# A change to a kernel

A Trainium2 kernel in raw Bass. Each change is traced through the code before it is run; then its result is given, and at the end why.

## The inputs

From the reference program:

~~~python
kernel_name = 'mk_xattn_ffn_d1_seqx_r8_e0f634'
~~~

The reference program's inputs, by name, type and shape:

~~~text
x: float32 [128, 64, 128]
ctx_1024: float32 [128, 64, 128]
mask_BxS2_bf0: bool [128, 64]
L0_xattn_Wq: float32 [128, 1024]
L0_xattn_Wk: float32 [128, 1024]
L0_xattn_Wv: float32 [128, 1024]
L0_xattn_Wo: float32 [1024, 128]
L0_xattn_bo: float32 [128]
L0_ffn_w_gate: float32 [512, 128]
L0_ffn_w_up: float32 [512, 128]
L0_ffn_w_down: float32 [128, 512]
~~~

## The kernel

This version passes the check below.

~~~python
import math
from contextlib import ExitStack
import numpy as np
import concourse.bass as bass
from concourse import mybir
F32 = mybir.dt.float32
F32R = mybir.dt.float32r
BF16 = mybir.dt.bfloat16
U8 = mybir.dt.uint8
ALU = mybir.AluOpType
ACT = mybir.ActivationFunctionType
AX = mybir.AxisListType.X
P = 128
FLT_MAX = float(np.finfo(np.float32).max)
ROUND = 1.5 * 2.0**23
EPS_LN = 1e-5
EPS_Q = 1e-5
QMAX = 127.0
def build(nc, x, ctx, mask, wq, wk, wv, wo, bo, w_gate, w_up, w_down, ident, causal, chooser, out):
    B, S, D = x.shape
    INNER = wq.shape[1]
    DH = 64
    H = INNER // DH
    HP = H // 2
    F = w_gate.shape[0]
    FB = F // P
    PAIRS = B * S // P
    GP = 4
    GROUPS = PAIRS // GP
    BODY = 2 * GP
    BODIES = PAIRS // BODY
    BANK = 512
    SCALE = DH ** -0.5
    assert D == P and 2 * S == P and H == 16 and PAIRS % BODY == 0 and F == BANK
    tok = lambda a: a.rearrange("b s d -> (b s) d").rearrange("(g q p) d -> g p q d", q=GP, p=P)
    x_g, ctx_g, out_g = tok(x), tok(ctx), tok(out)
    with ExitStack() as es:
        sb = lambda name, shape, dt=F32: es.enter_context(nc.sbuf_tensor(name, shape, dt))
        sem = lambda name: es.enter_context(nc.semaphore(name))
        ps = lambda name, n: es.enter_context(nc.psum_tensor(name, [P, n * BANK], F32))
        ps_s = ps("ps_s", 2)
        ps_kv = ps("ps_kv", 2)
        ps_a = ps("ps_a", 1)
        ps_b = ps("ps_b", 1)
        ps_g = ps("ps_g", 1)
        ps_u = ps("ps_u", 1)
        ps_x = ps_u[:, 0:P]
        id_sb = sb("id_sb", [P, P])
        causal_sb = sb("causal_sb", [P, S])
        bo_sb = sb("bo_sb", [P, D])
        m_hi = sb("m_hi", [P, 2, HP, D], F32R)
        m_lo = sb("m_lo", [P, 2, HP, D], F32R)
        n_hi = sb("n_hi", [P, 2, HP, D], F32R)
        n_lo = sb("n_lo", [P, 2, HP, D], F32R)
        wg_t = sb("wg_t", [P, F], BF16)
        wu_t = sb("wu_t", [P, F], BF16)
        wd_t = sb("wd_t", [P, FB, D], BF16)
        ws = sb("ws", [P, 3])
        ws_rec = sb("ws_rec", [P, 3])
        ws_half = sb("ws_half", [P, 1])
        neg_half = sb("neg_half", [P, 1])
        neg_round = sb("neg_round", [P, 1])
        bias_sb = sb("bias_sb", [P, PAIRS, S])
        ctx_in = [sb(f"ctx_in{i}", [P, GP, D]) for i in range(2)]
        x_in = [sb(f"x_in{i}", [P, GP, D]) for i in range(2)]
        x_res = [sb(f"x_res{i}", [P, GP, D]) for i in range(2)]
        xn = [sb(f"xn{i}", [P, GP, D]) for i in range(2)]
        xn_t = [sb(f"xn_t{i}", [P, GP * P]) for i in range(2)]
        ct_hi = [sb(f"ct_hi{i}", [P, GP * P], F32R) for i in range(2)]
        ct_lo = [sb(f"ct_lo{i}", [P, GP * P], F32R) for i in range(2)]
        kp = [sb(f"kp{i}", [P, H, GP * P]) for i in range(2)]
        x1 = [sb(f"x1_{i}", [P, GP, D]) for i in range(2)]
        vp = [sb(f"vp{i}", [P, 2, HP, D]) for i in range(2)]
        prob = [sb(f"prob{i}", [P, H, S]) for i in range(2)]
        prob_t = sb("prob_t", [P, HP, P])
        row_max = [sb(f"row_max{i}", [P, H]) for i in range(2)]
        row_sum = sb("row_sum", [P, H])
        row_rec = [sb(f"row_rec{i}", [P, H]) for i in range(2)]
        st1, mv1, ve1, rs1 = sb("st1", [P, 6]), sb("mv1", [P, 2]), sb("ve1", [P, 1]), sb("rs1", [P, 1])
        st2, mv2, ve2, rs2 = sb("st2", [P, 6]), sb("mv2", [P, 2]), sb("ve2", [P, 1]), sb("rs2", [P, 1])
        xn2 = sb("xn2", [P, D])
        xq = sb("xq", [P, D])
        xq_t = sb("xq_t", [P, P], BF16)
        amax2, clip2, qs2 = sb("amax2", [P, 1]), sb("clip2", [P, 1]), sb("qs2", [P, 1])
        g_half = sb("g_half", [P, 4])
        h_scale = sb("h_scale", [P, 4])
        o_scale = sb("o_scale", [P, 4])
        tanh_sb = sb("tanh_sb", [P, F])
        gated = sb("gated", [P, F])
        hid = sb("hid", [P, F])
        hid_q = sb("hid_q", [P, F])
        hid_b = sb("hid_b", [P, F], BF16)
        hid_t = sb("hid_t", [P, FB, P], BF16)
        amax3, clip3, rec3, qs3 = (sb(n, [P, 1]) for n in ("amax3", "clip3", "rec3", "qs3"))
        scratch = kp[1][:, :, :].rearrange("p a b -> p (a b)")
        cut = lambda i, n=1024: scratch[:, i * 1024:i * 1024 + n]
        w_raw = [cut(0), cut(1), cut(2)]
        w_t = [cut(3 + i).rearrange("p (a d) -> p a d", d=D) for i in range(3)]
        wo_sb = cut(6).rearrange("p (a d) -> p a d", d=D)
        f_raw = vp[1][:, :, :, :].rearrange("p b a e -> p (b a e)")[:, 0:3 * F].rearrange("p (w f) -> p w f", w=3)
        tern = [hid, hid_q, gated]
        ones_sb = xn2
        f_sum = row_sum
        spare = kp[0][0:2, :, :].rearrange("p a b -> p (a b)")
        mask_bf = spare[:, 2048:4096].bitcast(BF16)
        mask_u8 = spare[:, 4096:5120].bitcast(U8)
        choose_f = sb("choose_f", [2, P])
        choose = sb("choose", [2, P], BF16)
        wqkv_in = [sem(f"w{n}_in") for n in "kqv"]
        wo_in, ffn_in, id_in, mask_in, small_in, bo_in = (sem(n) for n in (
            "wo_in", "ffn_in", "id_in", "mask_in", "small_in", "bo_in"))
        ctx_loaded = [sem(f"ctx_loaded{i}") for i in range(2)]
        x_loaded = [sem(f"x_loaded{i}") for i in range(2)]
        xres_loaded = [sem(f"xres_loaded{i}") for i in range(2)]
        stored = [sem(f"stored{i}") for i in range(2)]
        const_set, absum_done, mean_ready, mean_done, tern_step = (sem(n) for n in (
            "const_set", "absum_done", "mean_ready", "mean_done", "tern_step"))
        wt_ready, wt_evac, tern_t, tern_evac = (sem(n) for n in (
            "wt_ready", "wt_evac", "tern_t", "tern_evac"))
        m_ready, m_hi_done, m_lo_done, n_ready, n_hi_done, n_lo_done = (sem(n) for n in (
            "m_ready", "m_hi_done", "m_lo_done", "n_ready", "n_hi_done", "n_lo_done"))
        mask_step, maskrow_ready, bias_done = sem("mask_step"), sem("maskrow_ready"), sem("bias_done")
        ctxt_ready, xnt_ready, k_ready, v_ready, scores_ready = (sem(n) for n in (
            "ctxt_ready", "xnt_ready", "k_ready", "v_ready", "scores_ready"))
        pt_ready, attn_ready, xqt_ready, gate_ready, up_ready, ht_moved, down_ready = (sem(n) for n in (
            "pt_ready", "attn_ready", "xqt_ready", "gate_ready", "up_ready", "ht_moved", "down_ready"))
        ctxt_evac, xnt_evac, k_evac, v_evac, pt_evac, xqt_evac, exp_done, tanh_done = (sem(n) for n in (
            "ctxt_evac", "xnt_evac", "k_evac", "v_evac", "pt_evac", "xqt_evac", "exp_done", "tanh_done"))
        ctlo_ready, biased, max_done, sum_step, ln1_step, xn_ready = (sem(n) for n in (
            "ctlo_ready", "biased", "max_done", "sum_step", "ln1_step", "xn_ready"))
        x1_done, ln2_step, xq_ready, h_step, hq_ready, hb_ready, x2_done = (sem(n) for n in (
            "x1_done", "ln2_step", "xq_ready", "h_step", "hq_ready", "hb_ready", "x2_done"))
        shifted, normed, rstd1_done, rstd2_done, xres_ready = (sem(n) for n in (
            "shifted", "normed", "rstd1_done", "rstd2_done", "xres_ready"))
        HEADS_BY_PARITY = [*range(0, H, 2), *range(1, H, 2)]
        LN1_STEPS, LN2_STEPS, H_STEPS = 3, 9, 7
        def live(it, c, back=0):
            return not isinstance(it, int) or 0 <= BODY * it + c - back < PAIRS
        def group_ahead(it, c, n):
            return not isinstance(it, int) or 2 * it + c // GP + n < GROUPS
        def first(it, c):
            return isinstance(it, int) and it == 0 and c == 0
        def v_bank(it, c, u):
            return (2, 0, 0, 2)[u] if group_ahead(it, c, 1) else (2, 0, 1, 3)[u]
        def slots(slot, tail):
            for it in range(BODIES):
                for c in range(BODY):
                    slot(it, c)
            for c in range(BODY, BODY + tail):
                slot(BODIES - 1, c)
        block = es.enter_context(nc.Block())
        @block.sync
        def _(sp):
            sp.dma_start(mask_u8.rearrange("b (p j) -> b p j", j=S),
                         mask.rearrange("(p b) j -> b p j", b=2)).then_inc(mask_in, 16)
            sp.dma_start(causal_sb[:], causal).then_inc(small_in, 16)
            sp.dma_start(choose_f[:], chooser).then_inc(small_in, 16)
            sp.dma_start(id_sb[:], ident).then_inc(id_in, 16)
            for w, src in enumerate((wk, wq, wv)):
                sp.dma_start(w_raw[w], src).then_inc(wqkv_in[w], 16)
            sp.dma_start(x_in[0][:], x_g[0]).then_inc(x_loaded[0], 16)
            sp.dma_start(ctx_in[0][:], ctx_g[0]).then_inc(ctx_loaded[0], 16)
            for w, t in enumerate((w_gate, w_up)):
                sp.dma_start(f_raw[:, w, :].rearrange("p (a d) -> p a d", d=D),
                             t.rearrange("(a p) d -> p a d", p=P)).then_inc(ffn_in, 16)
            sp.dma_start(f_raw[:, 2, :], w_down).then_inc(ffn_in, 16)
            sp.dma_start(wo_sb, wo.rearrange("(a p) e -> p a e", p=P)).then_inc(wo_in, 16)
            sp.dma_start(bo_sb[:], bo.rearrange("(o d) -> o d", o=1).broadcast_to([P, D])).then_inc(bo_in, 16)
            sp.dma_start(x_in[1][:], x_g[1]).then_inc(x_loaded[1], 16)
            sp.dma_start(ctx_in[1][:], ctx_g[1]).then_inc(ctx_loaded[1], 16)
            sp.dma_start(x_res[0][:], x_g[0]).then_inc(xres_loaded[0], 16)
            def load_inputs(g):
                par = g % 2
                sp.wait_ge(xn_ready, GP * (g - 2) + GP)
                sp.dma_start(x_in[par][:], x_g[g]).then_inc(x_loaded[par], 16)
                sp.wait_ge(ctxt_ready, g - 1)
                sp.dma_start(ctx_in[par][:], ctx_g[g]).then_inc(ctx_loaded[par], 16)
            def slot(it, c):
                s = BODY * it + c
                g, q, par = 2 * it + c // GP, c % GP, c // GP % 2
                if q == 3 and g > 0 and live(it, c):
                    sp.wait_ge(x2_done, GP * g)
                    sp.dma_start(out_g[g - 1], x1[1 - par][:]).then_inc(stored[1 - par], 16)
                if live(it, c, 3):
                    sp.wait_ge(hb_ready, s - 2)
                    if live(it, c, 4):
                        sp.wait_ge(down_ready, s - 3)
                    sp.dma_start_transpose(hid_t[:, :, :], hid_b[:, :]).then_inc(ht_moved, 16)
                if q == 1 and live(it, c) and group_ahead(it, c, 1):
                    if g:
                        sp.wait_ge(x1_done, GP * g)
                    sp.dma_start(x_res[1 - par][:], x_g[g + 1]).then_inc(xres_loaded[1 - par], 16)
                if q == 2 and live(it, c) and group_ahead(it, c, 3):
                    load_inputs(g + 3)
            load_inputs(2)
            slots(slot, 3)
            sp.wait_ge(x2_done, PAIRS - 1)
            sp.dma_start(out_g[GROUPS - 1][:, 0:GP - 1, :], x1[1][:, 0:GP - 1, :]).then_inc(stored[1], 16)
            sp.wait_ge(x2_done, PAIRS)
            sp.dma_start(out_g[GROUPS - 1][:, GP - 1, :], x1[1][:, GP - 1, :]).then_inc(stored[1], 16)
            sp.wait_ge(stored[0], 16 * BODIES)
            sp.wait_ge(stored[1], 16 * (BODIES + 1))
        @block.tensor
        def _(pe):
            mm = nc.tensor.matmul
            banks = [ps_s[:, 0:BANK], ps_s[:, BANK:], ps_kv[:, 0:BANK], ps_kv[:, BANK:],
                     ps_a[:, :], ps_b[:, :], ps_g[:, :], ps_u[:, :]]
            pe.wait_ge(mask_step, 2)
            for k in range(8):
                mm(banks[k], choose[:], mask_bf[:, k * BANK:(k + 1) * BANK],
                   start=True, stop=True).then_inc(maskrow_ready, 1)
            def transpose_ctx(par, dst):
                for k in range(GP):
                    t = nc.tensor.transpose(dst[:, k * P:(k + 1) * P], ctx_in[par][:, k, :], id_sb[:])
                t.then_inc(ctxt_ready, 1)
            def transpose_weights(w):
                pe.wait_ge(wqkv_in[w], 16)
                for half in range(2):
                    pe.wait_ge(bias_done, 2 * w + half + 1)
                    for k in range(4):
                        a = 4 * half + k
                        t = nc.tensor.transpose(banks[2 * w + half][:, k * P:(k + 1) * P],
                                                w_raw[w][:, a * P:(a + 1) * P], id_sb[:])
                    t.then_inc(wt_ready, 1)
            pe.wait_ge(id_in, 16)
            transpose_weights(0)
            transpose_weights(1)
            pe.wait_ge(ctx_loaded[0], 16)
            pe.wait_ge(bias_done, 7)
            transpose_ctx(0, ps_g)
            transpose_weights(2)
            pe.wait_ge(wt_evac, 4)
            for par in range(2):
                r = slice(DH * par, DH * par + DH)
                for half in range(2):
                    for k in range(4):
                        a = 4 * half + k
                        t = mm(banks[2 * par + half][:, k * P:(k + 1) * P], w_t[0][r, a, :], w_t[1][r, a, :],
                               start=True, stop=True)
                    t.then_inc(m_ready, 1)
            def transpose_x(par):
                for k in range(GP):
                    t = nc.tensor.transpose(ps_a[:, k * P:(k + 1) * P], xn[par][:, k, :], id_sb[:])
                t.then_inc(xnt_ready, 1)
            def k_unit(h, par, dst):
                hi, lo = m_hi[:, h % 2, h // 2, :], m_lo[:, h % 2, h // 2, :]
                mm(dst, hi, ct_hi[par][:], start=True, stop=False)
                mm(dst, hi, ct_lo[par][:], start=False, stop=False)
                mm(dst, lo, ct_hi[par][:], start=False, stop=True).then_inc(k_ready, 1)
            pe.wait_ge(ctlo_ready, 1)
            pe.wait_ge(bias_done, 8)
            for n, h in enumerate(HEADS_BY_PARITY):
                if n % 4 == 0:
                    pe.wait_ge(m_lo_done, n // 4 + 1)
                elif n == 3:
                    pe.wait_ge(m_lo_done, 2)
                if n == 4:
                    pe.wait_ge(wt_evac, 6)
                    pe.wait_ge(xn_ready, GP)
                    transpose_x(0)
                if n == 8:
                    pe.wait_ge(absum_done, 3)
                    pe.wait_ge(const_set, 3)
                    mm(ps_kv[:, 0:3], ones_sb[:], f_sum[:, 0:3], start=True, stop=True).then_inc(mean_ready, 1)
                if n == 12:
                    pe.wait_ge(ctx_loaded[1], 16)
                    transpose_ctx(1, ps_b)
                    pe.wait_ge(xn_ready, 2 * GP)
                    pe.wait_ge(xnt_evac, 1)
                    transpose_x(1)
                if n >= 4:
                    pe.wait_ge(k_evac, n - 3)
                k_unit(h, 0, banks[(6, 7, 0, 1)[n % 4]])
            def rest_of_setup():
                def transpose_ternary(w, dst):
                    pe.wait_ge(tern_step, 3 * w + 3)
                    for k in range(4):
                        t = nc.tensor.transpose(dst[:, k * P:(k + 1) * P], tern[w][:, k * P:(k + 1) * P], id_sb[:])
                    t.then_inc(tern_t, 1)
                pe.wait_ge(m_lo_done, 4)
                for w in range(2):
                    transpose_ternary(w, banks[2 + w])
                pe.wait_ge(wo_in, 16)
                pe.wait_ge(k_evac, H)
                for par in range(2):
                    r = slice(DH * par, DH * par + DH)
                    for half in range(2):
                        if par == 1:
                            pe.wait_ge(ctlo_ready, 2)
                            pe.wait_ge(xnt_evac, 2)
                        for k in range(4):
                            a = 4 * half + k
                            t = mm(banks[(6, 4)[par] + half][:, k * P:(k + 1) * P], w_t[2][r, a, :], wo_sb[r, a, :],
                                   start=True, stop=True)
                        t.then_inc(n_ready, 1)
                pe.wait_ge(tern_evac, 2)
                transpose_ternary(2, banks[3])
            def slot(it, c):
                s = BODY * it + c
                g, q, par = 2 * it + c // GP, c % GP, c // GP % 2
                def v_quarter(u):
                    v_dst = banks[v_bank(it, c, u)]
                    if live(it, c):
                        if first(it, c):
                            pe.wait_ge(n_lo_done, u + 1)
                        if u == 0 and live(it, c, 1):
                            pe.wait_ge(v_evac, 8 * s)
                        elif u == 1:
                            pe.wait_ge(biased, s + 1)
                        elif u and group_ahead(it, c, 1):
                            pe.wait_ge(v_evac, 8 * s + (4, 2)[u == 3])
                        h2, half = u // 2, u % 2
                        hi, lo = (w[:, h2, 4 * half:4 * half + 4, :].rearrange("p a e -> p (a e)") for w in (n_hi, n_lo))
                        cols = slice(q * P, q * P + P)
                        mm(v_dst, ct_hi[par][:, cols], hi, start=True, stop=False)
                        mm(v_dst, ct_hi[par][:, cols], lo, start=False, stop=False)
                        mm(v_dst, ct_lo[par][:, cols], hi, start=False, stop=True).then_inc(v_ready, 1)
                def k_quarter(u):
                    k_dst = banks[3] if u in (0, 3) else banks[1]
                    if live(it, c) and group_ahead(it, c, 1):
                        if first(it, c) and u == 0:
                            pe.wait_ge(tern_evac, 3)
                        if u != 1:
                            pe.wait_ge(k_evac, 16 + 4 * s + (0, None, 2, 1)[u])
                        k_unit(4 * q + u, 1 - par, k_dst)
                if live(it, c):
                    if q == 0:
                        pe.wait_ge(k_evac, 16 * g + 16)
                        pe.wait_ge(xnt_evac, g + 1)
                    if first(it, c):
                        pe.wait_ge(mean_done, 1)
                    if live(it, c, 1):
                        pe.wait_ge(v_evac, 8 * s - 2)
                        if not isinstance(it, int) or group_ahead(it, c - 1, 1):
                            pe.wait_ge(k_evac, 16 + 4 * s - 1)
                    for half in range(2):
                        for b in range(2):
                            cols = slice(q * P + b * S, q * P + b * S + S)
                            t = mm(ps_s[b * S:(b + 1) * S, half * BANK:(half + 1) * BANK], xn_t[par][:, cols],
                                   kp[par][:, half * 8:half * 8 + 8, cols], start=True, stop=True)
                    t.then_inc(scores_ready, 1)
                if first(it, c):
                    rest_of_setup()
                early = q == 0 and group_ahead(it, c, 1)
                if early:
                    v_quarter(0)
                if live(it, c, 2):
                    if live(it, c, 3):
                        pe.wait_ge(h_step, H_STEPS * (s - 3) + 2)
                    pe.wait_ge(xq_ready, s - 1)
                    nc.tensor.transpose(ps_x, xq[:], id_sb[:]).then_inc(xqt_ready, 1)
                if live(it, c) and q == 0 and group_ahead(it, c, 1):
                    pe.wait_ge(ctlo_ready, g + 2)
                    pe.wait_ge(xnt_evac, g + 2)
                def prob_transposes(half, dst):
                    for k in range(4):
                        a = 4 * half + k
                        t = nc.tensor.transpose(
                            dst[:, k * P:(k + 1) * P],
                            prob[(c - 1) % 2][:, 2 * a:2 * a + 2, :].rearrange("p h j -> p (h j)"), id_sb[:])
                    t.then_inc(pt_ready, 1)
                if live(it, c, 1):
                    pe.wait_ge(normed, 2 * s - 1)
                    if live(it, c, 2):
                        pe.wait_ge(x1_done, s - 1)
                    prob_transposes(0, ps_a)
                if live(it, c, 2):
                    pe.wait_ge(xqt_evac, s - 1)
                    mm(ps_g[:, :], xq_t[:], wg_t[:], start=True, stop=True).then_inc(gate_ready, 1)
                    mm(ps_u[:, :], xq_t[:], wu_t[:], start=True, stop=True).then_inc(up_ready, 1)
                if not early:
                    v_quarter(0)
                if live(it, c, 1):
                    pe.wait_ge(normed, 2 * s)
                    prob_transposes(1, ps_b)
                k_quarter(0)
                if live(it, c, 3):
                    pe.wait_ge(ht_moved, 16 * (s - 2))
                    if live(it, c, 1):
                        pe.wait_ge(pt_evac, 2 * s - 1)
                    for k in range(FB):
                        t = mm(ps_a[:, D:2 * D], hid_t[:, k, :], wd_t[:, k, :], start=(k == 0), stop=(k == FB - 1))
                    t.then_inc(down_ready, 1)
                v_quarter(1)
                k_quarter(1)
                if live(it, c, 1):
                    pe.wait_ge(pt_evac, 2 * s)
                    pe.wait_ge(v_evac, 8 * s)
                    if live(it, c, 3):
                        pe.wait_ge(x2_done, s - 2)
                    for a in range(HP):
                        for b in range(2):
                            t = mm(ps_a[b * S:(b + 1) * S, 0:D], prob_t[:, a, b * S:(b + 1) * S],
                                   vp[(c - 1) % 2][:, b, a, :], start=(a == 0), stop=(a == HP - 1))
                    t.then_inc(attn_ready, 1)
                v_quarter(2)
                k_quarter(2)
                k_quarter(3)
                v_quarter(3)
                if live(it, c) and q == GP - 1 and group_ahead(it, c, 2):
                    pe.wait_ge(ctx_loaded[par], 16 * (it + 2))
                    pe.wait_ge(xn_ready, GP * g + 3 * GP)
                    pe.wait_ge(x1_done, s)
                    transpose_ctx(par, ps_b)
                    transpose_x(par)
            slots(slot, 3)
        @block.scalar
        def _(act):
            copy = lambda dst, src, **kw: nc.scalar.activation(dst, src, ACT.Copy, **kw)
            banks = [ps_s[:, 0:BANK], ps_s[:, BANK:], ps_kv[:, 0:BANK], ps_kv[:, BANK:],
                     ps_a[:, :], ps_b[:, :], ps_g[:, :], ps_u[:, :]]
            flat = lambda t: t.rearrange("p a d -> p (a d)")
            def take_ctx(par, g, src=ps_b):
                act.wait_ge(ctxt_ready, g + 1)
                copy(ct_hi[par][:], src[:, :]).then_inc(ctxt_evac, 1)
            def take_weights(w):
                for half in range(2):
                    act.wait_ge(wt_ready, 2 * w + half + 1)
                    copy(flat(w_t[w][:, 4 * half:4 * half + 4, :]), banks[2 * w + half]).then_inc(wt_evac, 1)
            take_weights(0)
            take_weights(1)
            take_ctx(0, 0, ps_g)
            take_weights(2)
            for k in range(4):
                act.wait_ge(m_ready, k + 1)
                copy(flat(m_hi[:, k // 2, 4 * (k % 2):4 * (k % 2) + 4, :]), banks[k], scale=SCALE).then_inc(m_hi_done, 1)
            def take_x(par, g):
                act.wait_ge(xnt_ready, g + 1)
                copy(xn_t[par][:], ps_a[:, :]).then_inc(xnt_evac, 1)
            def take_k(par, h, n, bank):
                act.wait_ge(k_ready, n)
                copy(kp[par][:, h, :], banks[bank]).then_inc(k_evac, 1)
            for n, h in enumerate(HEADS_BY_PARITY):
                if n == 4:
                    take_x(0, 0)
                if n == 12:
                    take_ctx(1, 1)
                    take_x(1, 1)
                take_k(0, h, n + 1, (6, 7, 0, 1)[n % 4])
            def rest_of_setup():
                def take_ternary(w, dst):
                    act.wait_ge(tern_t, w + 1)
                    copy(dst, banks[(2, 3, 3)[w]]).then_inc(tern_evac, 1)
                take_ternary(0, wg_t[:, :])
                take_ternary(1, wu_t[:, :])
                for k in range(4):
                    act.wait_ge(n_ready, k + 1)
                    copy(flat(n_hi[:, k // 2, 4 * (k % 2):4 * (k % 2) + 4, :]),
                         banks[(6, 7, 4, 5)[k]]).then_inc(n_hi_done, 1)
                exponential(0, 0)
                take_ternary(2, flat(wd_t[:, :, :]))
            def exponential(s, c):
                act.wait_ge(shifted, s + 1)
                nc.scalar.activation(prob[c % 2][:], prob[c % 2][:], ACT.Exp).then_inc(exp_done, 1)
            def slot(it, c):
                s = BODY * it + c
                g, q, par = 2 * it + c // GP, c % GP, c // GP % 2
                def take_v(u):
                    if live(it, c):
                        h2, half = u // 2, u % 2
                        act.wait_ge(v_ready, 4 * s + u + 1)
                        for b in range(2):
                            copy(flat(vp[c % 2][h2 * S:(h2 + 1) * S, b, 4 * half:4 * half + 4, :]),
                                 banks[v_bank(it, c, u)][b * S:(b + 1) * S, :]).then_inc(v_evac, 1)
                def take_k_quarter(u):
                    if live(it, c) and group_ahead(it, c, 1):
                        take_k(1 - par, 4 * q + u, 16 + 4 * s + u + 1, (3, 1, 1, 3)[u])
                def take_probs(half, src):
                    if live(it, c, 1):
                        act.wait_ge(pt_ready, 2 * s - 1 + half)
                        copy(flat(prob_t[:, 4 * half:4 * half + 4, :]), src[:, :]).then_inc(pt_evac, 1)
                if first(it, c):
                    rest_of_setup()
                if live(it, c, 2):
                    act.wait_ge(xqt_ready, s - 1)
                    copy(xq_t[:], ps_x, bias=-ROUND).then_inc(xqt_evac, 1)
                take_probs(0, ps_a)
                if live(it, c, 2):
                    act.wait_ge(gate_ready, s - 1)
                    act.wait_ge(ln2_step, LN2_STEPS * (s - 1))
                    nc.scalar.activation(tanh_sb[:], ps_g[:, :], ACT.Tanh,
                                         scale=g_half[:, (c - 2) % 4:(c - 2) % 4 + 1]).then_inc(tanh_done, 1)
                if group_ahead(it, c, 1):
                    take_v(0)
                    take_probs(1, ps_b)
                else:
                    take_probs(1, ps_b)
                    take_v(0)
                take_k_quarter(0)
                take_v(1)
                if live(it, c) and not first(it, c):
                    exponential(s, c)
                take_k_quarter(1)
                take_v(2)
                take_k_quarter(2)
                take_k_quarter(3)
                take_v(3)
                if live(it, c) and q == GP - 1 and group_ahead(it, c, 2):
                    take_ctx(par, g + 2)
                    take_x(par, g + 2)
            slots(slot, 3)
        @block.vector
        def _(dve):
            v = nc.vector
            v.memset(ones_sb[:], 1.0).then_inc(const_set, 1)
            v.memset(neg_half[:], -0.5).then_inc(const_set, 1)
            v.memset(neg_round[:], -ROUND).then_inc(const_set, 1)
            banks = [ps_s[:, 0:BANK], ps_s[:, BANK:], ps_kv[:, 0:BANK], ps_kv[:, BANK:],
                     ps_a[:, :], ps_b[:, :], ps_g[:, :], ps_u[:, :]]
            flat = lambda t: t.rearrange("p a d -> p (a d)")
            dve.wait_ge(mask_in, 16)
            v.tensor_copy(mask_bf, mask_u8).then_inc(mask_step, 1)
            dve.wait_ge(small_in, 32)
            v.tensor_copy(choose[:], choose_f[:]).then_inc(mask_step, 1)
            for k in range(8):
                dve.wait_ge(maskrow_ready, k + 1)
                n = BANK // S
                v.scalar_tensor_tensor(bias_sb[:, k * n:(k + 1) * n, :],
                                       banks[k].rearrange("p (n j) -> p n j", j=S), -FLT_MAX,
                                       causal_sb[:].rearrange("p (o j) -> p o j", o=1).broadcast_to([P, n, S]),
                                       ALU.mult, ALU.min).then_inc(bias_done, 1)
            def ln1_stats(par, q, t, first):
                if first is not None:
                    dve.wait_ge(x_loaded[par], first)
                v.bn_stats(st1[:], x_in[par][:, q, :]).then_inc(ln1_step, 1)
            def ln1_aggregate(t):
                v.bn_aggr(mv1[:], st1[:]).then_inc(ln1_step, 1)
                dve.wait_ge(ln1_step, LN1_STEPS * t + 2)
                v.tensor_scalar(ve1[:], mv1[:, 1:2], EPS_LN, None, ALU.add).then_inc(ln1_step, 1)
            def ln1_apply(par, q, t):
                dve.wait_ge(rstd1_done, t + 1)
                v.tensor_scalar(xn[par][:, q, :], x_in[par][:, q, :], mv1[:, 0:1], rs1[:],
                                ALU.subtract, ALU.mult).then_inc(xn_ready, 1)
            def split_ctx(par, g, src=ps_b):
                dve.wait_ge(ctxt_evac, g + 1)
                v.tensor_tensor(ct_lo[par][:], src[:, :], ct_hi[par][:].bitcast(F32), ALU.subtract).then_inc(ctlo_ready, 1)
            def low_part(dst, src, hi, factor, done):
                v.scalar_tensor_tensor(flat(dst), src, factor, flat(hi).bitcast(F32),
                                       ALU.mult, ALU.subtract).then_inc(done, 1)
            def m_low(k):
                dve.wait_ge(m_hi_done, k + 1)
                half = slice(4 * (k % 2), 4 * (k % 2) + 4)
                low_part(m_lo[:, k // 2, half, :], banks[k], m_hi[:, k // 2, half, :], SCALE, m_lo_done)
            def first_ln1(par, q, meanwhile=None):
                t = GP * par + q
                ln1_stats(par, q, t, 16 if q == 0 else None)
                dve.wait_ge(ln1_step, LN1_STEPS * t + 1)
                ln1_aggregate(t)
                if meanwhile is not None:
                    m_low(meanwhile)
                ln1_apply(par, q, t)
            for q in range(GP):
                if q == 2:
                    split_ctx(0, 0, ps_g)
                first_ln1(0, q, (None, None, 0, 1)[q])
            m_low(2)
            m_low(3)
            dve.wait_ge(ffn_in, 48)
            for w in range(3):
                v.tensor_reduce(f_sum[:, w:w + 1], f_raw[:, w, :], AX, ALU.add,
                                apply_absolute_value=True).then_inc(absum_done, 1)
            for q in range(GP):
                first_ln1(1, q)
            dve.wait_ge(mean_ready, 1)
            v.tensor_scalar(ws[:], ps_kv[:, 0:3], 1.0 / (F * D), EPS_Q, ALU.mult, ALU.max).then_inc(mean_done, 1)
            dve.wait_ge(mean_done, 1)
            v.reciprocal(ws_rec[:], ws[:]).then_inc(mean_done, 1)
            v.tensor_scalar(ws_half[:], ws[:, 0:1], 0.5, None, ALU.mult).then_inc(mean_done, 1)
            dve.wait_ge(mean_done, 3)
            for w in range(3):
                v.tensor_scalar(tern[w][:], f_raw[:, w, :], ws_rec[:, w:w + 1], ROUND,
                                ALU.mult, ALU.add).then_inc(tern_step, 1)
                dve.wait_ge(tern_step, 3 * w + 1)
                v.tensor_scalar(tern[w][:], tern[w][:], ROUND, 1.0, ALU.subtract, ALU.min).then_inc(tern_step, 1)
                dve.wait_ge(tern_step, 3 * w + 2)
                v.tensor_scalar(tern[w][:], tern[w][:], -1.0, None, ALU.max).then_inc(tern_step, 1)
            split_ctx(1, 1)
            def rest_of_setup():
                for k in range(4):
                    dve.wait_ge(n_hi_done, k + 1)
                    half = slice(4 * (k % 2), 4 * (k % 2) + 4)
                    low_part(n_lo[:, k // 2, half, :], banks[(6, 7, 4, 5)[k]], n_hi[:, k // 2, half, :], 1.0, n_lo_done)
            def slot(it, c):
                s = BODY * it + c
                g, q, par = 2 * it + c // GP, c % GP, c // GP % 2
                if live(it, c) and q == 0 and group_ahead(it, c, 1) and not first(it, c):
                    split_ctx(1 - par, g + 1)
                if live(it, c):
                    dve.wait_ge(scores_ready, s + 1)
                    pair_bias = bias_sb[:, s:s + 1, :] if isinstance(it, int) else bias_sb[:, bass.ds(s, 1), :]
                    v.tensor_tensor(prob[c % 2][:], ps_s[:, :].rearrange("p (h j) -> p h j", j=S),
                                    pair_bias.broadcast_to([P, H, S]), ALU.add).then_inc(biased, 1)
                    dve.wait_ge(biased, s + 1)
                    v.tensor_reduce(row_max[c % 2][:], prob[c % 2][:], AX, ALU.max).then_inc(max_done, 1)
                if first(it, c):
                    rest_of_setup()
                ffn, ahead = live(it, c, 2), live(it, c) and group_ahead(it, c, 2)
                kf, f = (c - 2) % 4, H_STEPS * (s - 2)
                if ahead:
                    ln1_stats(par, q, s + BODY, 16 * (it + 2) if q == 0 else None)
                    dve.wait_ge(ln1_step, LN1_STEPS * (s + BODY) + 1)
                if ffn:
                    dve.wait_ge(tanh_done, s - 1)
                    v.scalar_tensor_tensor(gated[:], tanh_sb[:], 1.0, ps_g[:, :], ALU.add, ALU.mult).then_inc(h_step, 1)
                if ahead:
                    ln1_aggregate(s + BODY)
                if live(it, c, 3):
                    dve.wait_ge(h_step, H_STEPS * (s - 2))
                    dve.wait_ge(down_ready, s - 2)
                    d = (c - 3) % BODY
                    o = x1[d // GP][:, d % GP, :]
                    v.scalar_tensor_tensor(o, ps_a[:, D:2 * D], o_scale[:, d % 4:d % 4 + 1], o,
                                           ALU.mult, ALU.add).then_inc(x2_done, 1)
                if ffn:
                    dve.wait_ge(h_step, f + 1)
                    dve.wait_ge(up_ready, s - 1)
                    v.tensor_tensor(hid[:], gated[:], ps_u[:, :], ALU.mult).then_inc(h_step, 1)
                if ffn:
                    dve.wait_ge(h_step, f + 2)
                    v.tensor_reduce(amax3[:], hid[:], AX, ALU.max, apply_absolute_value=True).then_inc(h_step, 1)
                    dve.wait_ge(h_step, f + 3)
                    v.tensor_scalar(clip3[:], amax3[:], h_scale[:, kf:kf + 1], EPS_Q, ALU.mult, ALU.max).then_inc(h_step, 1)
                    dve.wait_ge(h_step, f + 4)
                    v.reciprocal(rec3[:], clip3[:]).then_inc(h_step, 1)
                    dve.wait_ge(h_step, f + 5)
                    v.tensor_scalar(qs3[:], rec3[:], h_scale[:, kf:kf + 1], QMAX, ALU.mult, ALU.mult).then_inc(h_step, 1)
                if ahead:
                    ln1_apply(par, q, s + BODY)
                if ffn:
                    dve.wait_ge(h_step, f + 6)
                    if live(it, c, 3):
                        dve.wait_ge(hb_ready, s - 2)
                    v.tensor_scalar(hid_q[:], hid[:], qs3[:], ROUND, ALU.mult, ALU.add).then_inc(hq_ready, 1)
                if live(it, c, 1):
                    d = (c - 1) % BODY
                    kn, n = d % 4, LN2_STEPS * (s - 1)
                    x1_d = x1[d // GP][:, kn, :]
                    if kn == 0:
                        if isinstance(it, int):
                            gd = (s - 1) // GP
                            dve.wait_ge(xres_ready, gd + 1)
                            if gd >= 2:
                                dve.wait_ge(stored[gd % 2], 16 * (gd // 2))
                        else:
                            dve.wait_ge(xres_ready, 2 * it + d // GP + 1)
                            dve.wait_ge(stored[d // GP], 16 * it)
                    dve.wait_ge(attn_ready, s)
                    v.tensor_tensor(x1_d, ps_a[:, 0:D], x_res[d // GP][:, kn, :], ALU.add).then_inc(x1_done, 1)
                    dve.wait_ge(x1_done, s)
                    v.bn_stats(st2[:], x1_d).then_inc(ln2_step, 1)
                    dve.wait_ge(ln2_step, n + 1)
                if ffn:
                    v.tensor_scalar(o_scale[:, kf:kf + 1], clip3[:], ws[:, 2:3], 1.0 / QMAX,
                                    ALU.mult, ALU.mult).then_inc(h_step, 1)
                if live(it, c, 1):
                    v.bn_aggr(mv2[:], st2[:]).then_inc(ln2_step, 1)
                    dve.wait_ge(ln2_step, n + 2)
                    v.tensor_scalar(ve2[:], mv2[:, 1:2], EPS_LN, None, ALU.add).then_inc(ln2_step, 1)
                if live(it, c):
                    dve.wait_ge(exp_done, s + 1)
                    v.tensor_reduce(row_sum[:], prob[c % 2][:], AX, ALU.add).then_inc(sum_step, 1)
                    dve.wait_ge(sum_step, 2 * s + 1)
                    v.reciprocal(row_rec[c % 2][:], row_sum[:]).then_inc(sum_step, 1)
                if live(it, c, 1):
                    dve.wait_ge(rstd2_done, s)
                    v.tensor_scalar(xn2[:], x1_d, mv2[:, 0:1], rs2[:], ALU.subtract, ALU.mult).then_inc(ln2_step, 1)
                    dve.wait_ge(ln2_step, n + 4)
                    v.tensor_reduce(amax2[:], xn2[:], AX, ALU.max, apply_absolute_value=True).then_inc(ln2_step, 1)
                    dve.wait_ge(ln2_step, n + 5)
                    v.tensor_scalar(clip2[:], amax2[:], EPS_Q, 1.0 / QMAX, ALU.max, ALU.mult).then_inc(ln2_step, 1)
                    dve.wait_ge(ln2_step, n + 6)
                    v.reciprocal(qs2[:], clip2[:]).then_inc(ln2_step, 1)
                    v.tensor_scalar(g_half[:, kn:kn + 1], clip2[:], ws_half[:], None, ALU.mult).then_inc(ln2_step, 1)
                    dve.wait_ge(ln2_step, n + 7)
                    if ffn:
                        dve.wait_ge(xqt_ready, s - 1)
                    v.tensor_scalar(xq[:], xn2[:], qs2[:], ROUND, ALU.mult, ALU.add).then_inc(xq_ready, 1)
                    dve.wait_ge(ln2_step, n + 8)
                    v.tensor_scalar(h_scale[:, kn:kn + 1], g_half[:, kn:kn + 1], clip2[:], ws[:, 1:2],
                                    ALU.mult, ALU.mult).then_inc(ln2_step, 1)
            slots(slot, 3)
        @block.gpsimd
        def _(pool):
            p = nc.gpsimd
            def rstd(dst, src, done):
                p.tensor_tensor(dst[:], src[:], neg_half[:], ALU.pow).then_inc(done, 1)
            def residual(par, g, loaded):
                pool.wait_ge(xres_loaded[par], loaded)
                p.tensor_tensor(x_res[par][:], x_res[par][:],
                                bo_sb[:].rearrange("p (o d) -> p o d", o=1).broadcast_to([P, GP, D]),
                                ALU.add).then_inc(xres_ready, 1)
            pool.wait_ge(const_set, 3)
            for t in range(2 * GP):
                pool.wait_ge(ln1_step, LN1_STEPS * (t + 1))
                rstd(rs1, ve1, rstd1_done)
            pool.wait_ge(bo_in, 16)
            def slot(it, c):
                s = BODY * it + c
                q, par = c % GP, c // GP % 2
                rows = lambda t: t[:].rearrange("p (h o) -> p h o", o=1).broadcast_to([P, H, S])
                if live(it, c) and q == 0:
                    residual(par, 2 * it + par, 16 * (it + 1))
                if live(it, c):
                    pool.wait_ge(max_done, s + 1)
                    p.tensor_tensor(prob[c % 2][:], prob[c % 2][:], rows(row_max[c % 2]),
                                    ALU.subtract).then_inc(shifted, 1)
                if live(it, c) and group_ahead(it, c, 2):
                    pool.wait_ge(ln1_step, LN1_STEPS * (s + BODY + 1))
                    rstd(rs1, ve1, rstd1_done)
                if live(it, c, 2):
                    pool.wait_ge(hq_ready, s - 1)
                    if live(it, c, 3):
                        pool.wait_ge(ht_moved, 16 * (s - 2))
                    p.tensor_tensor(hid_b[:], hid_q[:], neg_round[:].broadcast_to([P, F]), ALU.add).then_inc(hb_ready, 1)
                if live(it, c, 1):
                    pool.wait_ge(ln2_step, LN2_STEPS * (s - 1) + 3)
                    rstd(rs2, ve2, rstd2_done)
                if live(it, c):
                    pool.wait_ge(sum_step, 2 * s + 2)
                    for half in range(2):
                        heads = slice(8 * half, 8 * half + 8)
                        p.tensor_tensor(prob[c % 2][:, heads, :], prob[c % 2][:, heads, :],
                                        rows(row_rec[c % 2])[:, heads, :], ALU.mult).then_inc(normed, 1)
            slots(slot, 3)
_INS = ["x", "ctx_1024", "mask_BxS2_bf0", "L0_xattn_Wq", "L0_xattn_Wk", "L0_xattn_Wv", "L0_xattn_Wo",
        "L0_xattn_bo", "L0_ffn_w_gate", "L0_ffn_w_up", "L0_ffn_w_down"]
def kernel(**inputs):
    import concourse.bacc as bacc
    from concourse.bass_utils import run_bass_kernel_spmd
    nc = bacc.Bacc("TRN2", target_bir_lowering=False, num_devices=1)
    arrays, args = {}, []
    for name in _INS:
        a = np.ascontiguousarray(inputs[name])
        arrays[f"in_{name}"] = a
    S = inputs["x"].shape[1]
    i, j = np.arange(P)[:, None] % S, np.arange(S)[None, :]
    arrays["c_ident"] = np.eye(P, dtype=np.float32)
    arrays["c_causal"] = np.where(j > i, -FLT_MAX, 0.0).astype(np.float32)
    arrays["c_chooser"] = (np.arange(P)[None, :] // S == np.arange(2)[:, None]).astype(np.float32)
    for name, a in arrays.items():
        args.append(nc.dram_tensor(name, a.shape, mybir.dt.from_np(a.dtype), kind="ExternalInput").ap())
    out = nc.dram_tensor("out", inputs["x"].shape, F32, kind="ExternalOutput").ap()
    build(nc, *args, out)
    r = run_bass_kernel_spmd(nc, [arrays], core_ids=[0])
    return r.results[0]["out"]
~~~

## The check

Each version is built for the chip and then run in the instruction-level simulator with its race detector on. The run must end, and the outputs must be finite and agree with the reference within bounds. A version can fail by a data race, a semaphore race, a deadlock, NaN or inf, wrong values, a read of memory that it has not written, or a refusal by the build. The simulator fills memory that was never written with NaN and refuses most reads of bytes that still belong to an earlier tile.

## Change 1, to the kernel above

~~~diff
--- before.py
+++ after.py
@@ -71,6 +71,7 @@
         kp = [sb(f"kp{i}", [P, H, GP * P]) for i in range(2)]
         x1 = [sb(f"x1_{i}", [P, GP, D]) for i in range(2)]
         vp = [sb(f"vp{i}", [P, 2, HP, D]) for i in range(2)]
+        v_rows = [sb(f"v_rows{i}", [P, HP, D]) for i in range(2)]
         prob = [sb(f"prob{i}", [P, H, S]) for i in range(2)]
         prob_t = sb("prob_t", [P, HP, P])
         row_max = [sb(f"row_max{i}", [P, H]) for i in range(2)]
@@ -113,6 +114,7 @@
         x_loaded = [sem(f"x_loaded{i}") for i in range(2)]
         xres_loaded = [sem(f"xres_loaded{i}") for i in range(2)]
         stored = [sem(f"stored{i}") for i in range(2)]
+        v_moved = [sem(f"v_moved{i}") for i in range(2)]
         const_set, absum_done, mean_ready, mean_done, tern_step = (sem(n) for n in (
             "const_set", "absum_done", "mean_ready", "mean_done", "tern_step"))
         wt_ready, wt_evac, tern_t, tern_evac = (sem(n) for n in (
@@ -181,11 +183,19 @@
                 if q == 3 and g > 0 and live(it, c):
                     sp.wait_ge(x2_done, GP * g)
                     sp.dma_start(out_g[g - 1], x1[1 - par][:]).then_inc(stored[1 - par], 16)
-                if live(it, c, 3):
-                    sp.wait_ge(hb_ready, s - 2)
-                    if live(it, c, 4):
-                        sp.wait_ge(down_ready, s - 3)
-                    sp.dma_start_transpose(hid_t[:, :, :], hid_b[:, :]).then_inc(ht_moved, 16)
+                for h2 in range(2):
+                    if h2 == 1 and live(it, c, 3):
+                        sp.wait_ge(hb_ready, s - 2)
+                        if live(it, c, 4):
+                            sp.wait_ge(down_ready, s - 3)
+                        sp.dma_start_transpose(hid_t[:, :, :], hid_b[:, :]).then_inc(ht_moved, 16)
+                    if live(it, c):
+                        sp.wait_ge(v_evac, 4 * s + 2 * h2 + 2)
+                        if live(it, c, 2):
+                            sp.wait_ge(attn_ready, s - 1)
+                        for b in range(2):
+                            sp.dma_start(vp[c % 2][h2 * S:(h2 + 1) * S, b, :, :],
+                                         v_rows[h2][b * S:(b + 1) * S, :, :]).then_inc(v_moved[h2], 16)
                 if q == 1 and live(it, c) and group_ahead(it, c, 1):
                     if g:
                         sp.wait_ge(x1_done, GP * g)
@@ -304,11 +314,11 @@
                         if first(it, c):
                             pe.wait_ge(n_lo_done, u + 1)
                         if u == 0 and live(it, c, 1):
-                            pe.wait_ge(v_evac, 8 * s)
+                            pe.wait_ge(v_evac, 4 * s)
                         elif u == 1:
                             pe.wait_ge(biased, s + 1)
                         elif u and group_ahead(it, c, 1):
-                            pe.wait_ge(v_evac, 8 * s + (4, 2)[u == 3])
+                            pe.wait_ge(v_evac, 4 * s + (2, 1)[u == 3])
                         h2, half = u // 2, u % 2
                         hi, lo = (w[:, h2, 4 * half:4 * half + 4, :].rearrange("p a e -> p (a e)") for w in (n_hi, n_lo))
                         cols = slice(q * P, q * P + P)
@@ -330,7 +340,7 @@
                     if first(it, c):
                         pe.wait_ge(mean_done, 1)
                     if live(it, c, 1):
-                        pe.wait_ge(v_evac, 8 * s - 2)
+                        pe.wait_ge(v_evac, 4 * s - 1)
                         if not isinstance(it, int) or group_ahead(it, c - 1, 1):
                             pe.wait_ge(k_evac, 16 + 4 * s - 1)
                     for half in range(2):
@@ -385,7 +395,8 @@
                 k_quarter(1)
                 if live(it, c, 1):
                     pe.wait_ge(pt_evac, 2 * s)
-                    pe.wait_ge(v_evac, 8 * s)
+                    pe.wait_ge(v_moved[0], 32 * s)
+                    pe.wait_ge(v_moved[1], 32 * s)
                     if live(it, c, 3):
                         pe.wait_ge(x2_done, s - 2)
                     for a in range(HP):
@@ -459,9 +470,9 @@
                     if live(it, c):
                         h2, half = u // 2, u % 2
                         act.wait_ge(v_ready, 4 * s + u + 1)
-                        for b in range(2):
-                            copy(flat(vp[c % 2][h2 * S:(h2 + 1) * S, b, 4 * half:4 * half + 4, :]),
-                                 banks[v_bank(it, c, u)][b * S:(b + 1) * S, :]).then_inc(v_evac, 1)
+                        if live(it, c, 1):
+                            act.wait_ge(v_moved[h2], 32 * s)
+                        copy(flat(v_rows[h2][:, 4 * half:4 * half + 4, :]), banks[v_bank(it, c, u)]).then_inc(v_evac, 1)
                 def take_k_quarter(u):
                     if live(it, c) and group_ahead(it, c, 1):
                         take_k(1 - par, 4 * q + u, 16 + 4 * s + u + 1, (3, 1, 1, 3)[u])
~~~

### Trace

1. The hunks in order.
   - `v_rows`: two new fp32 SBUF tensors [128, 8, 128], 4096 bytes per partition each.
   - `v_moved`: two new semaphores.
   - SP slot: the `hid_t` transpose moves into a loop over `h2`. It now sits behind new waits on `v_evac` and `attn_ready`, and behind two SBUF-to-SBUF DMAs from `v_rows` to `vp` that increment `v_moved[h2]`.
   - PE `v_quarter`: the `v_evac` thresholds are halved.
   - PE scores: the wait `8 * s - 2` becomes `4 * s - 1`.
   - PE attention: waits on `v_moved[0]` and `v_moved[1]` at `32 * s` replace the wait on `v_evac`.
   - ACT `take_v`: one full 128-partition copy into `v_rows[h2]` with one increment, after a wait on `v_moved[h2]`.

2. Does the space still fit? The mask columns fill 8 banks of 512 at 64 per pair, so there are 64 pairs and `bias_sb` takes 16384 bytes. The large items are `kp` 65536, `m_*` and `n_*` 32768, `bias_sb` 16384, `vp` 16384, seven double-buffered pairs 28672, `x1` 4096, `prob` 8192, `prob_t` 4096, and FFN tiles and the rest about 17000. That is roughly 193 KB before and 201.5 KB after. The Trainium skill's SBUF page gives about 208 KiB usable (212992 bytes), so about 11 KB remains.

3. Are the new DMAs legal? Both sides are SBUF, with 64 partitions in dim 0 and 1024 contiguous elements (8 by 128) per partition. The source starts at partition `b * S` and the destination at `h2 * S`. Dtypes match, so there is no cast on SP. The partition shift is between two APs of one DMA, which each carry their own start. The ACT copy keeps 128 partitions on both sides. Nothing here is refused by a printed rule.

4. Does the new layout hold the same values? The old copy put rows `b * S:(b + 1) * S` of a bank at `vp[h2 * S:..., b, 4 * half...]`. The new one puts the bank in `v_rows[h2][:, 4 * half...]`, and the DMA sends rows `b` to `vp[h2 * S:..., b]`. The mapping is identical.

5. Are the `v_evac` thresholds right? There is now one increment per quarter, so after slot s, quarter u, the count is 4s+u+1. Quarter 2 reuses bank 0 from quarter 1 and waits for 4s+2; quarter 3 reuses bank 2 from quarter 0 and waits for 4s+1. Scores write `ps_s` (banks 0 and 1) and wait for `4 * s - 1`. With another group ahead, quarter 2 of slot s-1 brings 4(s-1)+3 = 4s-1, which frees bank 0. When no group is ahead, quarters use banks 2, 0, 1, 3, and bank 1 belongs to quarter 2, again 4s-1. These agree with the old counts halved.

6. Can a `v_moved` wait be met by the wrong increments? Each `h2` gets two DMAs of 16 per slot, 32 in all. ACT in slot s waits for 32s before refilling `v_rows[h2]`, and slot s DMAs wait for that refill. So no increment from slot s can exist before 32s is complete, and the total can be reached only with both earlier DMAs landed. The DMA page's warning about shared semaphores does not bite at a full total.

7. Is `vp` rewritten too soon? The slot s DMA writes `vp[c % 2]`, last read by the attention matmuls of slot s-1, which consume slot s-2. `sp.wait_ge(attn_ready, s - 1)` covers them, since the attention in slot s-1 is increment s-1. For slot 2 that is `attn_ready >= 1`, given in slot 1. That closes it.

8. What does SP's new order demand of the other queues? Slot 0: SP waits `v_evac >= 2`, then 4; PE runs quarters 0 to 3 with no transpose needed, since `live(it, c, 3)` is false, and ACT's first `v_moved` wait starts at slot 1. Slot 1: SP waits 6 then 8; PE's attention wants 32 in each `v_moved`, supplied in slot 0. Slot 2: SP waits 10 then 12, with `attn_ready >= 1`; PE still has no down projection. All three slots drain.

9. Slot 3 (s=3), the first with `live(it, c, 3)` true. SP at `h2 == 0` skips the transpose, which is guarded by `h2 == 1`, and reaches `sp.wait_ge(v_evac, 4 * s + 2 * h2 + 2)`, which is 12+0+2 = 14. The fourteenth increment is ACT's copy of quarter 1 in slot 3: slots 0 to 2 give 12, quarter 0 gives 13, quarter 1 gives 14.

10. When does PE issue quarter 1 of slot 3? The PE order is scores, xq transpose, first probability transposes, gate and up, `v_quarter(0)` (q is 3, so not early), second probability transposes, `k_quarter(0)`, then `pe.wait_ge(ht_moved, 16 * (s - 2))`, which is 16, then the down matmuls, and only then `v_quarter(1)`.

11. Who raises `ht_moved` to 16? The sole incrementer is `sp.dma_start_transpose(hid_t...)`. Slots 0, 1 and 2 do not issue it. Its first issue is in slot 3, inside the `h2 == 1` pass, behind the wait for 14 of step 9. Thus SP waits for ACT's quarter 1 copy, ACT waits for `v_ready >= 14`, PE has not issued that matmul because it waits for `ht_moved >= 16`, and SP has not issued the transpose. The cycle has no other exit.

12. Could some other path supply the increment? Nothing else touches `ht_moved`, and `v_evac` has only the `take_v` site. Each engine runs its block in program order. In the earlier code the transpose depended only on `hb_ready` and `down_ready`, so the PE wait could be met. DVE would also stop at `down_ready >= 1`.

13. The remaining risk, `vp[1]` overlaying `f_raw`: its first new write is in slot 1, after v evacuations that follow `n_lo_done` work, which DVE does after the ternary steps. It is ordered.

14. Weighing: space, operands, layout, thresholds and reuse close. The cycle in steps 9 to 11 needs no particular timing and occurs at slot 3 on every schedule. The forecast is that SP, PE and ACT stop there in a deadlock.

Verdict before the run: it deadlocks (chance of passing: 2 in 100).

### Result

The version deadlocked.

~~~text
DeadlockException: Deadlock detected!
simulate(): machine quiescent with 6 timeline(s) still parked — deadlock:
  Core 0: PE waits for SP, SP waits for ACT, ACT waits for PE.
  Core 0: PE is stuck at I-1297 (EventSemaphore, just before kernel.py:392): ht_moved (Sem147) is 0 and must be >= 16. SP I-103 (DmaTransposeAnt, kernel.py:191) would add 16, but comes 3 instructions after I-99, where SP is stuck; 63 more instructions would add to it.
  Core 0: SP is stuck at I-99 (EventSemaphore, just before kernel.py:197): v_evac (Sem152) is 13 and must be >= 14. ACT I-6512 (Activation, kernel.py:420) would add 1, but comes 1 instruction after I-6511, where ACT is stuck; 242 more instructions would add to it.
  Core 0: ACT is stuck at I-6511 (EventSemaphore, just before kernel.py:420): v_ready (Sem140) is 13 and must be >= 14. PE I-1305 (Matmult, kernel.py:327) would add 1, but comes 7 instructions after I-1297, where PE is stuck; 242 more instructions would add to it.
  Core 0: PL is stuck at I-12269 (EventSemaphore, just before kernel.py:725): hq_ready (Sem167) is 1 and must be >= 2. DVE I-8688 (TensorScalarPtr, kernel.py:644) would add 1, but comes 9 instructions after I-8672, where DVE is stuck; 62 more instructions would add to it.
  Core 0: DVE is stuck at I-8672 (TensorScalarPtr, kernel.py:623): down_ready (Sem148) is 0 and must be >= 1. PE I-1301 (Matmult, kernel.py:392) would add 1, but comes 4 instructions after I-1297, where PE is stuck; 63 more instructions would add to it.
~~~

## Trying a fix

Step 11 found it: `ht_moved` is 0 of 16 for PE, SP is stuck at `v_evac` 13 of 14, ACT at `v_ready` 13 of 14. `hid_t`'s transpose must be issued before the slot's first `v_evac` wait, so its guard moves to `h2 == 0`.

~~~diff
--- before.py
+++ after.py
@@ -185,5 +185,5 @@
                     sp.dma_start(out_g[g - 1], x1[1 - par][:]).then_inc(stored[1 - par], 16)
                 for h2 in range(2):
-                    if h2 == 1 and live(it, c, 3):
+                    if h2 == 0 and live(it, c, 3):
                         sp.wait_ge(hb_ready, s - 2)
                         if live(it, c, 4):
~~~

In slot s the transpose then needs only `hb_ready` s-2 and `down_ready` s-3, both from slot s-1, besides SP's own earlier work. SP's slot s-1 ends on `v_evac` 4s, which ACT reaches without anything from slot s. In the tail the pass for `h2 == 0` still runs. ACT's `v_moved` waits order the later increments. No space is added; a hidden fault in the SBUF moves is the remaining risk, and it looks small. Chance of passing: 91 in 100.

The patched version passed the check.

The pass confirms that the ring is gone; the patched version was not run on a chip. It cures the fault and keeps the change, except the transpose's place between the two moves: the `h2 == 0` moves now follow its waits. "must be issued before" holds only for PE's printed order: `v_quarter(1)` ahead of the `ht_moved` wait is another place, untested. "ends on `v_evac` 4s" is false where slot s-1 has q 1 or 2 and a load with a wait of its own follows.

## Why change 1 failed

The rule comes from the code and the message: each engine obeys its waits in program order, so an increment that another engine needs must not stand behind a wait which only that engine's later work can meet, directly or through a third engine. In the kernel before change 1, SP had no `v_evac` wait at all, and the transpose's own waits were only `hb_ready` and `down_ready`. A chip would hang too: the Trainium skill's page on debugging hangs lists unsatisfiable semaphore waits as a cause (not run).

The trace in hindsight. The forecast was right, and by the true cause. Steps 9 to 11 decided it, and the message also bears out step 12's DVE stop at `down_ready >= 1`. Step 12's "depended only on" is too strong: SP also had to pass the earlier waits of its queue, such as those of `load_inputs(2)`. The build accepted the space and operands of steps 2 and 3. The patched version keeps the layout, thresholds and `v_moved` counts of steps 4 to 6 and the reuse wait of step 7, and it passed with them together; no run tested each alone. On a chip they are not run.

To carry over. When a wait is added on an in-order queue ahead of an existing instruction, find the increment it needs and follow its producers from engine to engine: check whether any of them must first pass a wait that only the delayed instruction, or one behind it on the same queue, can meet. Begin at the first slot where the delayed instruction is live.
